# A change to a kernel

A Trainium2 kernel in raw Bass. Each change is traced through the code before it is run; then its result is given, and at the end why.

## The inputs

The reference program's inputs, by name, type and shape:

~~~text
x: float32 [16, 512, 128]
adj: float32 [512, 512]
L0_gnn_alpha_train: float32 [512]
L0_gnn_w: float32 [128, 128]
L0_gnn_d: float32 [128]
L0_gnn_fc_in_w: float32 [128, 128]
L0_gnn_fc_in_b: float32 [128]
L1_gnn_W_lin: float32 [128, 128]
L1_gnn_W_val: float32 [128, 128]
L1_gnn_a: float32 [4, 32]
L1_gnn_W_out: float32 [128, 128]
L1_gnn_src: int32 [256]
L1_gnn_dst: int32 [256]
~~~

## The kernel

This version passes the check below. Parts that the changes do not touch are left out, as marked.

~~~python
from contextlib import ExitStack
from math import comb
import concourse.bass as bass
from concourse import mybir
ALU = mybir.AluOpType
ACT = mybir.ActivationFunctionType
AX_X = mybir.AxisListType.X
F32 = mybir.dt.float32
F32R = mybir.dt.float32r
I32 = mybir.dt.int32
U32 = mybir.dt.uint32
P = 128
STEPS = 8
DT = 1.0 / STEPS
POW = 3
LN_EPS = 1e-5
LOG_EPS = 1e-8
SLOPE = 0.2
FAR = -1e30
LEAST = -3e38
def gnn_two_layers(nc, x, adj, alpha, w, d, fc_w, fc_b, W_lin, W_val, a, W_out, src, dst, out):
    B, N, D = x.shape
    E = src.shape[0]
    HEADS, DH = a.shape
    NT = N // P
    ET = E // P
    GB = 4
    NG = B // GB
    W = GB * D
    GH = GB * HEADS
    BLOCKS = (STEPS + POW) // POW
    assert D == P and N == NT * P and E == 2 * P and NT == 4 and BLOCKS == 3 and W == 512
    with ExitStack() as ctx:
        def sb(name, shape, dt=F32, where=ctx):
            return where.enter_context(nc.sbuf_tensor(name, shape, dt))
        def sem(name):
            return ctx.enter_context(nc.semaphore(name))
        X = sb("X", [P, NG, GB, NT, D])
        MT = [sb(f"MT{j}_{k}", [P, NT, N], F32R) for j in (1, 2, 3) for k in ("hi", "lo")]
# ... lines 40 to 42 left out
        TB = sb("TB", [P, NT, D])
# ... lines 44 to 73 left out
        with ExitStack() as early:
            A = sb("A", [P, NT, N], F32, early)
# ... lines 76 to 118 left out
        def ztk(k):
            return zt[:, k * D:(k + 1) * D] if k < STEPS else feat[:, 3, :]
        def ccols(i):
            return small[:, 22 + POW * i:22 + POW * (i + 1)]
        bank = [ctx.enter_context(nc.psum_tensor(f"bank{i}", [P, 512], F32)) for i in range(8)]
        PV, PZ, PA, PL = bank[0:2], bank[2:4], bank[4:6], bank[6:8]
        names = """ld_adj ld_alpha ld_w ld_stack ld_cols ld_idx ld_l1 iota_done
# ... lines 126 to 129 left out
            x0_t x0_hi x0_lo v_mm v_hi v_lo z_mm z_hi z_lo a1_mm a1_sum c_hi c_lo a2_mm a2_out
            ln2_step ln2_var ln2_std h_t h_hi h_lo g_mm g_hi g_lo u_mm u_t u_lr q_mm q_cp e_mm
            soft_step e_shift e_exp attn_ready bc_mm av_f av_hi av_lo y_mm y_hi y_lo s_mm s_out stored
            """.split()
        S = type("Semaphores", (), {n: sem(n) for n in names})
# ... lines 135 to 137 left out
        def xg(g, b=None, t=None):
            v = X[:, bass.ds(g, 1), :, :, :]
            if t is None:
                return v[:, :, b, :, :].rearrange("p o t d -> p (o t) d")
            if b is None:
                return v[:, :, :, t, :].rearrange("p o b d -> p (o b) d")
            return v[:, :, b, t, :].rearrange("p o d -> p (o d)")
        def ht(t):
            return (lrt if t % 2 else xt)[:, :]
        def part(t):
            return slice(t * P, (t + 1) * P)
        block = ctx.enter_context(nc.Block())
        @block.sync
        def _(sp):
# ... lines 152 to 165 left out
            with sp.Fori(0, NG) as g:
                sp.wait_ge(S.s_out, g * NT + NT)
                sp.dma_start(out_d[bass.ds(g, 1)].rearrange("o p b t d -> (o p) b t d"),
                             X[:, bass.ds(g, 1), :, :, :].rearrange("p o b t d -> p (o b) t d")).then_inc(S.stored, 16)
# ... lines 170 to 188 left out
        def _(pe):
            def product(o, ah, al, bh, bl, start, stop):
                pe.matmul(o, ah, bh, start=start, stop=False)
                pe.matmul(o, ah, bl, start=False, stop=False)
                return pe.matmul(o, al, bh, start=False, stop=stop)
            def setup_features():
                pe.wait_ge(S.id_done, 1)
                pe.wait_ge(S.ld_w, 16)
                pe.transpose(PZ[0][:, 0:P], wraw[:, 0, :], ident[:, :]).then_inc(S.r_mm, 1)
                pe.wait_ge(S.r_sb, 2)
                pe.matmul(PZ[0][:, P:2 * P], wTd, wT, start=True, stop=True).then_inc(S.r_mm, 1)
            def setup_power(i):
                if i == 1:
                    pe.wait_ge(S.ld_stack, 32)
                    pe.wait_ge(S.r_sb, 3)
                else:
                    pe.wait_ge(S.st_sb, i - 1)
                pe.matmul(PZ[1][:, 0:2 * D + 1], R, stack[:, i - 1, :], start=True, stop=True).then_inc(S.st_mm, 1)
            def setup_transposes():
                for c in range(NT):
                    if c == 0:
                        pe.wait_ge(S.m_done, NT)
                    for t in range(NT):
                        mm = pe.transpose((PV + PA)[c][:, part(t)], Mf[:, t, c, :], ident[:, :])
                    mm.then_inc(S.mt_mm, 1)
            def setup_square(j, inh, inl):
                pe.wait_ge(S.m_lo, 1)
                pe.wait_ge(S.mt_lo, NT * (j - 1))
                for c in range(NT):
                    for t in range(NT):
                        mm = product((PV + PA)[c][:, :], Mh[:, t, c, :], Ml[:, t, c, :], inh[:, t, :], inl[:, t, :],
                                     t == 0, t == NT - 1)
                    mm.then_inc(S.mt_mm, 1)
            def setup_z():
                for k in range(STEPS + 1):
                    if k == 0:
                        pe.wait_ge(S.zt_done, 1)
                    if k >= 2:
                        pe.wait_ge(S.zk_lo, k - 1)
                    pe.transpose(PZ[k % 2][:, 0:P], ztk(k), ident[:, :]).then_inc(S.zt_mm, 1)
            def setup_weights():
                pe.wait_ge(S.ld_l1, 48)
                for i in range(3):
                    mm = pe.transpose(PL[0][:, part(i)], wraw[:, 1 + i, :], ident[:, :])
                mm.then_inc(S.w_mm3, 1)
            def setup_bias():
                pe.wait_ge(S.tb_step, 3)
                pe.wait_ge(S.w_lo, 1)
                pe.wait_ge(S.mt_lo, 2 * NT)
                n = 0
                for j, parts in enumerate(([onesr[:, :]], [M1h, M1l], [M2h, M2l])):
                    for m in parts:
                        for t in range(NT if j else 1):
                            rhs = m[:, t, :] if j else onesr[:, :]
                            mm = pe.matmul(PL[0][:, :], rowsel[:, j, :], rhs, start=(n == 0), stop=(n == 4 * NT))
                            n += 1
                mm.then_inc(S.tb_mm, 1)
                for i in range(BLOCKS):
                    mm = pe.transpose(PL[1][0:POW, part(i)], ccols(i), ident[:, :])
                mm.then_inc(S.tb_mm, 1)
                pe.wait_ge(S.u_sb, 2)
                for t in range(NT):
                    if t >= 2:
                        pe.wait_ge(S.bb_sb, t - 1)
                    pe.matmul(PL[t % 2][:, 0:BLOCKS * D], urow[:, part(t)], crow[:, :], start=True, stop=True).then_inc(S.tb_mm, 1)
                pe.wait_ge(S.mt_lo, 3 * NT)
                for r in range(2):
                    pe.wait_ge(S.tb_lo, r + 1)
                    for t in range(NT):
                        for m in range(NT):
                            mm = product(PL[r][:, part(t)], M3h[:, m, part(t)], M3l[:, m, part(t)],
                                         tbh[:, m, :], tbl[:, m, :], m == 0, m == NT - 1)
                    mm.then_inc(S.tb_mm, 1)
            def setup_edges():
                pe.wait_ge(S.ed_step, 5)
                pe.wait_ge(S.tb_out, 1)
                for s in range(2):
                    for t in range(ET):
                        mm = pe.matmul(PL[0][:, s * E:(s + 1) * E], ecolb[:, s, t, :], perm[:, t, :], start=(t == 0), stop=(t == ET - 1))
                for r in range(ET):
                    for t in range(ET):
                        mm = pe.matmul(PL[1][:, 2 * r:2 * r + 2], perm[:, t, part(r)], colf[:, t, :], start=(t == 0), stop=(t == ET - 1))
                mm.then_inc(S.ed_mm, 1)
            def setup_logs():
                pe.wait_ge(S.ed_log, 2)
                for t in range(ET):
                    mm = pe.matmul(PL[0][0:GH, part(t)], logb[:, t, :], ident[:, :], start=True, stop=True)
                mm.then_inc(S.lg_mm, 1)
            def powers(g, b):
                n = g * GB + b
                pe.wait_ge(S.x0_lo, n + 1)
                xs = b % 2
                for j in range(POW):
                    i = g * (GB * POW) + (b * POW + j)
                    o = PV[(b * POW + j) % 2]
                    first = type(g) is int and g == 0 and b == 0
                    if not (first and j < 2):
                        pe.wait_ge(S.v_lo, i - 1)
                    if first and j < 2:
                        pe.wait_ge(S.mt_lo, 3 * NT)
                    for t in range(NT):
                        if j == 0:
                            pe.matmul(o[:, part(t)], x0h[:, xs, t, :], identr[:, :], start=True, stop=False)
                            mm = pe.matmul(o[:, part(t)], x0l[:, xs, t, :], identr[:, :], start=False, stop=True)
                        else:
                            mh, ml = (M1h, M1l) if j == 1 else (M2h, M2l)
                            mm = product(o[:, :], x0h[:, xs, t, :], x0l[:, xs, t, :], mh[:, t, :], ml[:, t, :],
                                         t == 0, t == NT - 1)
                    mm.then_inc(S.v_mm, 1)
            def blocks(g, b):
                for t in range(NT):
                    i = g * (GB * NT) + (b * NT + t)
                    if t == 0:
                        pe.wait_ge(S.v_lo, g * (GB * POW) + (b * POW + POW))
                    if type(g) is int and g == 0 and b == 0 and t < 2:
                        pe.wait_ge(S.zk_lo, STEPS + 1)
                    else:
                        pe.wait_ge(S.z_lo, i - 1)
                    o = PZ[t % 2][:, 0:BLOCKS * D]
                    for j in range(POW):
                        mm = product(o, Vh[:, b % 2, j, part(t)], Vl[:, b % 2, j, part(t)], Zh[:, j, :], Zl[:, j, :],
                                     j == 0, j == POW - 1)
                    mm.then_inc(S.z_mm, 1)
            def cube(g, t, stage):
                if stage == 1:
                    if t == 0:
                        pe.wait_ge(S.z_lo, g * (GB * NT) + GB * NT)
                        if not (type(g) is int and g == 0):
                            pe.wait_ge(S.av_f, g * 2)
                    if t >= 2:
                        pe.wait_ge(S.a1_sum, g * NT + (t - 1))
                    bh, bl = B2h, B2l
                else:
                    if t == 0:
                        pe.wait_ge(S.c_lo, g * NT + NT)
                    if t >= 2:
                        pe.wait_ge(S.a2_out, g * NT + (t - 1))
                    bh, bl = Ch, Cl
                for m in range(NT):
                    mm = product(PA[t % 2][:, :], M3h[:, m, part(t)], M3l[:, m, part(t)], bh[:, m, :], bl[:, m, :],
                                 m == 0, m == NT - 1)
                mm.then_inc(S.a1_mm if stage == 1 else S.a2_mm, 1)
            def gather(g, b):
                if b == 0:
                    pe.wait_ge(S.h_lo, g * NT + NT)
                if b < 2:
                    pe.wait_ge(S.s_out, g * NT)
                elif b == 2:
                    pe.wait_ge(S.u_lr, g * 2 + 1)
                else:
                    pe.wait_ge(S.q_cp, g * 2 + 1)
                o = PL[b % 2][:, :]
                for t in range(NT):
                    pe.matmul(o, Ch[:, t, part(b)], gat[:, t, :], start=(t == 0), stop=False)
                    mm = pe.matmul(o, Cl[:, t, part(b)], gat[:, t, :], start=False, stop=(t == NT - 1))
                mm.then_inc(S.g_mm, 1)
            def project(g, p):
                pe.wait_ge(S.g_lo, g * GB + (2 * p + 2))
                product(PL[0][:, :], linh[:, :], linl[:, :], Gh[:, :, 0:E], Gl[:, :, 0:E], True, True).then_inc(S.u_mm, 1)
                product(PL[1][:, :], valh[:, :], vall[:, :], Gh[:, :, E:2 * E], Gl[:, :, E:2 * E], True, True).then_inc(S.q_mm, 1)
            def scores(g, p):
                pe.wait_ge(S.u_lr, g * 2 + (p + 1))
                if p == 0:
                    pe.wait_ge(S.a2_out, g * NT + NT)
                for b in range(2 * p, 2 * p + 2):
                    mm = pe.matmul(PA[0][0:GH, 0:E], apad[:, b, :], lr[:, (b % 2) * E:(b % 2 + 1) * E],
                                   start=(b == 0), stop=(b == GB - 1))
                mm.then_inc(S.e_mm, 1)
            def spread(g, p):
                if p == 0:
                    pe.wait_ge(S.attn_ready, g + 1)
                for b in range(2 * p, 2 * p + 2):
                    mm = pe.matmul(PA[1 - p][:, (b % 2) * E:(b % 2 + 1) * E], sel[:, b, :], sm[1][:, :], start=True, stop=True)
                mm.then_inc(S.bc_mm, 1)
            def project_out(g, p):
                pe.wait_ge(S.av_lo, g * 2 + (p + 1))
                if p == 0:
                    pe.wait_ge(S.u_lr, g * 2 + 2)
                    pe.wait_ge(S.q_cp, g * 2 + 2)
                for t in range(ET):
                    for b in range(2 * p, 2 * p + 2):
                        mm = product(PL[t][:, part(b)], avh[:, b % 2, part(t)], avl[:, b % 2, part(t)],
                                     outh[:, :], outl[:, :], True, True)
                mm.then_inc(S.y_mm, 1)
            def scatter(g, t):
                if t == 0:
                    pe.wait_ge(S.y_lo, g * ET + ET)
                if t >= 2:
                    pe.wait_ge(S.s_out, g * NT + (t - 1))
                for r in range(ET):
                    pe.matmul(PL[t % 2][:, :], scat[:, r, part(t)], Gh[:, r, :], start=(r == 0), stop=False)
                    mm = pe.matmul(PL[t % 2][:, :], scat[:, r, part(t)], Gl[:, r, :], start=False, stop=(r == ET - 1))
                mm.then_inc(S.s_mm, 1)
            def first_body():
                powers(0, 0)
                powers(0, 1)
                setup_z()
                blocks(0, 0)
                powers(0, 2)
                setup_bias()
                blocks(0, 1)
                powers(0, 3)
                setup_edges()
                blocks(0, 2)
                blocks(0, 3)
                setup_logs()
                pe.wait_ge(S.ed_done, 2)
                for stage in (1, 2):
                    for t in range(NT):
                        cube(0, t, stage)
            def body(g):
                l = g - 1
                powers(g, 0)
                powers(g, 1)
                gather(l, 0)
                gather(l, 1)
                blocks(g, 0)
                project(l, 0)
                powers(g, 2)
                scores(l, 0)
                gather(l, 2)
                gather(l, 3)
                blocks(g, 1)
                project(l, 1)
                powers(g, 3)
                scores(l, 1)
                blocks(g, 2)
                spread(l, 0)
                blocks(g, 3)
                spread(l, 1)
                project_out(l, 0)
                cube(g, 0, 1)
                cube(g, 1, 1)
                project_out(l, 1)
                cube(g, 2, 1)
                cube(g, 3, 1)
                scatter(l, 0)
                scatter(l, 1)
                cube(g, 0, 2)
                scatter(l, 2)
                scatter(l, 3)
                for t in range(1, NT):
                    cube(g, t, 2)
            setup_features()
            setup_power(1)
            setup_transposes()
            for i in range(2, STEPS + 1):
                setup_power(i)
            setup_square(2, M1h, M1l)
            setup_weights()
            setup_square(3, M2h, M2l)
            first_body()
            with pe.Fori(1, NG - 1) as g:
                body(g)
            body(NG - 1)
            l = NG - 1
            for p in range(2):
                gather(l, 2 * p)
                gather(l, 2 * p + 1)
                project(l, p)
                scores(l, p)
            for p in range(2):
                spread(l, p)
                project_out(l, p)
            for t in range(NT):
                scatter(l, t)
        @block.scalar
        def _(act):
            def copy(o, i):
                return act.activation(o, i, ACT.Copy)
            def x0_round(g, b):
                n = g * GB + b
                act.wait_ge(S.x0_t, n + 1)
                if not (type(g) is int and g == 0 and b < 2):
                    act.wait_ge(S.v_mm, n * POW - POW)
                act.activation(x0h[:, b % 2, :, :].rearrange("p t d -> p (t d)"), xt[:, :], ACT.Relu).then_inc(S.x0_hi, 1)
            def powers(g, b):
                n = g * GB + b
                for j in range(POW):
                    act.wait_ge(S.v_mm, g * (GB * POW) + (b * POW + j + 1))
                    if j == 0 and not (type(g) is int and g == 0 and b < 2):
                        act.wait_ge(S.z_mm, n * NT - NT)
                    copy(Vh[:, b % 2, j, :], PV[(b * POW + j) % 2][:, :]).then_inc(S.v_hi, 1)
            def blocks(g, b):
                for t in range(NT):
                    act.wait_ge(S.z_mm, g * (GB * NT) + (b * NT + t + 1))
                    if b == 0 and t == 0:
                        if type(g) is int and g == 0:
                            act.wait_ge(S.mt_mm, 3 * NT)
                            act.wait_ge(S.tb_step, 2)
                            act.wait_ge(S.zt_done, 1)
                        else:
                            act.wait_ge(S.c_lo, g * NT)
                            act.wait_ge(S.a1_mm, g * NT)
                    copy(B1[:, t, part(b)], PZ[t % 2][:, D:2 * D])
                    copy(B2h[:, t, part(b)], PZ[t % 2][:, 2 * D:3 * D]).then_inc(S.z_hi, 1)
            def middle(g, t):
                act.wait_ge(S.a1_sum, g * NT + (t + 1))
                if t == 0 and not (type(g) is int and g == 0):
                    act.wait_ge(S.g_mm, g * GB)
                copy(Ch[:, t, :], B1[:, t, :]).then_inc(S.c_hi, 1)
            def second_norm(g):
                act.wait_ge(S.ln2_var, g + 1)
                act.activation(lnw[:, 4, :], lnw[:, 3, :], ACT.Sqrt).then_inc(S.ln2_std, 1)
                for t in range(NT):
                    act.wait_ge(S.h_t, g * NT + (t + 1))
                    if t == 0:
                        act.wait_ge(S.a2_mm, g * NT + NT)
                    act.activation(Ch[:, t, :], ht(t), ACT.Relu).then_inc(S.h_hi, 1)
            def gather(g, b):
                act.wait_ge(S.g_mm, g * GB + (b + 1))
                if b == 0 and not (type(g) is int and g == 0):
                    act.wait_ge(S.s_mm, g * NT)
                if b == 2:
                    act.wait_ge(S.q_mm, g * 2 + 1)
                copy(Gh[:, b % 2, :], PL[b % 2][:, :]).then_inc(S.g_hi, 1)
            def project(g, p):
                act.wait_ge(S.u_mm, g * 2 + (p + 1))
                if not (type(g) is int and g == 0 and p == 0):
                    act.wait_ge(S.u_lr, g * 2 + p)
                act.activation(lrt[:, :], PL[0][:, :], ACT.Copy, scale=SLOPE).then_inc(S.u_t, 1)
                act.wait_ge(S.q_mm, g * 2 + (p + 1))
                if p == 0 and not (type(g) is int and g == 0):
                    act.wait_ge(S.av_lo, g * 2)
                copy(vv[:, 2 * p:2 * p + 2, :].rearrange("p b e -> p (b e)"), PL[1][:, :]).then_inc(S.q_cp, 1)
            def exponent(g):
                act.wait_ge(S.e_shift, g + 1)
                act.activation(sm[2][:, :], sm[1][:, :], ACT.Exp).then_inc(S.e_exp, 1)
            def weigh(g, p):
                act.wait_ge(S.av_f, g * 2 + (p + 1))
                if not (type(g) is int and g == 0 and p == 0):
                    act.wait_ge(S.y_mm, g * 2 + p)
                copy(avh[:, :, :].rearrange("p b e -> p (b e)"),
                     vv[:, 2 * p:2 * p + 2, :].rearrange("p b e -> p (b e)")).then_inc(S.av_hi, 1)
            def edge_out(g, t):
                if t == 0:
                    act.wait_ge(S.y_mm, g * 2 + 2)
                copy(Gh[:, t, :], PL[t][:, :]).then_inc(S.y_hi, 1)
            def setup():
                act.wait_ge(S.ld_alpha, 16)
                act.activation(small[:, 16:16 + NT], small[:, 0:NT], ACT.Sigmoid).then_inc(S.sig_done, 1)
                act.wait_ge(S.m_done, NT)
                copy(Mh[:, :, :, :].rearrange("p t c q -> p (t c q)"), Mf[:, :, :, :].rearrange("p t c q -> p (t c q)")).then_inc(S.m_hi, 1)
                for c in range(NT):
                    act.wait_ge(S.mt_mm, c + 1)
                    copy(M1h[:, c, :], (PV + PA)[c][:, :]).then_inc(S.mt_hi, 1)
                act.wait_ge(S.ln1_var, 1)
                act.activation(lnw[:, 4, :], lnw[:, 3, :], ACT.Sqrt).then_inc(S.ln1_std, 1)
                for j, m in ((1, M2h), (2, M3h)):
                    for c in range(NT):
                        act.wait_ge(S.mt_mm, NT * j + c + 1)
                        copy(m[:, c, :], (PV + PA)[c][:, :]).then_inc(S.mt_hi, 1)
                    if j == 1:
                        act.wait_ge(S.w_mm3, 1)
                        for i, m3 in enumerate((linh, valh, outh)):
                            copy(m3[:, :], PL[0][:, part(i)]).then_inc(S.w_hi, 1)
                        for g in range(1, NG):
                            act.wait_ge(S.ln1_var, g + 1)
                            act.activation(lnw[:, 4, :], lnw[:, 3, :], ACT.Sqrt).then_inc(S.ln1_std, 1)
                        x0_round(0, 0)
                        x0_round(0, 1)
            def setup_z():
                for k in range(STEPS + 1):
                    act.wait_ge(S.zt_mm, k + 1)
                    copy(Zh[:, k % POW, part(k // POW)], PZ[k % 2][:, 0:P]).then_inc(S.zk_hi, 1)
            def setup_bias():
                act.wait_ge(S.tb_mm, 1)
                copy(urow, PL[0][0:POW, :]).then_inc(S.u_sb, 1)
                act.wait_ge(S.tb_mm, 2)
                copy(crow[:, :], PL[1][0:POW, 0:BLOCKS * D]).then_inc(S.u_sb, 1)
                for t in range(NT):
                    act.wait_ge(S.tb_mm, 3 + t)
                    copy(bb[:, t, :], PL[t % 2][:, 0:BLOCKS * D]).then_inc(S.bb_sb, 1)
                act.wait_ge(S.bb_sb, NT)
                copy(tbh[:, :, :], bb[:, :, 2 * D:3 * D]).then_inc(S.tb_hi, 1)
                act.wait_ge(S.tb_step, 4)
                copy(tbh[:, :, :], TB[:, :, :]).then_inc(S.tb_hi, 1)
            def setup_logs():
                act.wait_ge(S.ed_log, 1)
                act.activation(picked[:, :], picked[:, :], ACT.Ln).then_inc(S.ed_pick, 1)
            def first_body():
                powers(0, 0)
                x0_round(0, 2)
                powers(0, 1)
                x0_round(0, 3)
                setup_z()
                blocks(0, 0)
                powers(0, 2)
                x0_round(1, 0)
                setup_bias()
                blocks(0, 1)
                powers(0, 3)
                x0_round(1, 1)
                blocks(0, 2)
                blocks(0, 3)
                setup_logs()
                for t in range(NT):
                    middle(0, t)
                second_norm(0)
            def body(g, last):
                l = g - 1
                powers(g, 0)
                x0_round(g, 2)
                powers(g, 1)
                x0_round(g, 3)
                gather(l, 0)
                gather(l, 1)
                blocks(g, 0)
                project(l, 0)
                powers(g, 2)
                if not last:
                    x0_round(g + 1, 0)
                gather(l, 2)
                gather(l, 3)
                blocks(g, 1)
                project(l, 1)
                powers(g, 3)
                if not last:
                    x0_round(g + 1, 1)
                exponent(l)
                blocks(g, 2)
                weigh(l, 0)
                blocks(g, 3)
                weigh(l, 1)
                middle(g, 0)
                middle(g, 1)
                for t in range(ET):
                    edge_out(l, t)
                middle(g, 2)
                middle(g, 3)
                second_norm(g)
            setup()
# ... lines 621 to 635 left out
        def _(dve):
            def tt(o, x_, y_, op):
                return dve.tensor_tensor(o, x_, y_, op)
            def ts(o, x_, s1, s2, op0, op1=None):
                return dve.tensor_scalar(o, x_, s1, s2, op0, op1) if op1 is not None else dve.tensor_scalar(o, x_, s1, s2, op0)
            def stt(o, x_, s, y_, op0, op1):
                return dve.scalar_tensor_tensor(out=o, in0=x_, scalar=s, in1=y_, op0=op0, op1=op1)
            def low(o, v, hi):
                return tt(o, v, hi.bitcast(F32), ALU.subtract)
            def norm_small(g, count, step, var, std, mean_out, rstd_out):
                st = stats[:, :, :]
                me, ve, mo, vo = st[:, :, 1], st[:, :, 2], st[:, :, 4], st[:, :, 5]
                tt(lnw[:, 0, :], me, mo, ALU.add)
                tt(lnw[:, 1, :], me, mo, ALU.subtract)
                tt(lnw[:, 2, :], ve, vo, ALU.add).then_inc(step, 1)
                dve.wait_ge(step, count + 1)
                tt(lnw[:, 1, :], lnw[:, 1, :], lnw[:, 1, :], ALU.mult)
                ts(mean_out, lnw[:, 0, :], 0.5, None, ALU.mult).then_inc(step, 1)
                dve.wait_ge(step, count + 2)
                stt(lnw[:, 2, :], lnw[:, 1, :], D / 4.0, lnw[:, 2, :], ALU.mult, ALU.add).then_inc(step, 1)
                dve.wait_ge(step, count + 3)
                ts(lnw[:, 3, :], lnw[:, 2, :], 1.0 / D, LN_EPS, ALU.mult, ALU.add).then_inc(var, 1)
                dve.wait_ge(std, g + 1)
                dve.reciprocal(lnw[:, 5, :], lnw[:, 4, :]).then_inc(step, 1)
                dve.wait_ge(step, count + 4)
                tt(lnw[:, 0, :], lnw[:, 5, :], lnw[:, 5, :], ALU.mult).then_inc(step, 1)
                dve.wait_ge(step, count + 5)
                tt(lnw[:, 0, :], lnw[:, 0, :], lnw[:, 3, :], ALU.mult).then_inc(step, 1)
                dve.wait_ge(step, count + 6)
                ts(lnw[:, 0, :], lnw[:, 0, :], -0.5, 1.5, ALU.mult, ALU.add).then_inc(step, 1)
                dve.wait_ge(step, count + 7)
                tt(rstd_out, lnw[:, 5, :], lnw[:, 0, :], ALU.mult).then_inc(step, 1)
                dve.wait_ge(step, count + NORM_STEPS)
            NORM_STEPS = 8
            def first_norm(g):
                dve.wait_ge(x_loaded[g], 16)
                for b in range(GB):
                    for t in range(NT):
                        mm = dve.bn_stats(stats[:, b * NT + t, :], X[:, g, b, t, :])
                mm.then_inc(S.ln1_done, 1)
                dve.wait_ge(S.ln1_done, g + 1)
                n = GB * NT
                norm_small(g, g * NORM_STEPS, S.ln1_step, S.ln1_var, S.ln1_std,
                           mean1[:, g * n:(g + 1) * n], rstd1[:, g * n:(g + 1) * n])
            def x0_norm(g, b):
                n = g * GB + b
                if not (type(g) is int and n == 0):
                    dve.wait_ge(S.x0_lo, n)
                if b == 2 and not (type(g) is int and g == 0):
                    dve.wait_ge(S.h_lo, g * NT)
                for t in range(NT):
                    n = g * (GB * NT) + (b * NT + t)
                    mm = ts(xt[:, part(t)], xg(g, b, t), mean1[:, bass.ds(n, 1)], rstd1[:, bass.ds(n, 1)],
                            ALU.subtract, ALU.mult)
                mm.then_inc(S.x0_t, 1)
            def x0_low(g, b):
                dve.wait_ge(S.x0_hi, g * GB + (b + 1))
                stt(x0l[:, b % 2, :, :].rearrange("p t d -> p (t d)"), xt[:, :], 0.0,
                    x0h[:, b % 2, :, :].rearrange("p t d -> p (t d)").bitcast(F32), ALU.max, ALU.subtract).then_inc(S.x0_lo, 1)
            def powers(g, b):
                for j in range(POW):
                    dve.wait_ge(S.v_hi, g * (GB * POW) + (b * POW + j + 1))
                    low(Vl[:, b % 2, j, :], PV[(b * POW + j) % 2][:, :], Vh[:, b % 2, j, :]).then_inc(S.v_lo, 1)
            def blocks(g, b):
                for t in range(NT):
                    dve.wait_ge(S.z_hi, g * (GB * NT) + (b * NT + t + 1))
                    tt(xg(g, b, t), PZ[t % 2][:, 0:D], xg(g, b, t), ALU.add)
                    low(B2l[:, t, part(b)], PZ[t % 2][:, 2 * D:3 * D], B2h[:, t, part(b)]).then_inc(S.z_lo, 1)
            def middle_sum(g, t):
                dve.wait_ge(S.a1_mm, g * NT + (t + 1))
                tt(B1[:, t, :], PA[t % 2][:, :], B1[:, t, :], ALU.add).then_inc(S.a1_sum, 1)
            def middle_low(g, t):
                dve.wait_ge(S.c_hi, g * NT + (t + 1))
                low(Cl[:, t, :], B1[:, t, :], Ch[:, t, :]).then_inc(S.c_lo, 1)
            def first_layer(g, t):
                dve.wait_ge(S.a2_mm, g * NT + (t + 1))
                tt(xg(g, None, t), PA[t % 2][:, :].rearrange("p (b d) -> p b d", b=GB), xg(g, None, t), ALU.add).then_inc(S.a2_out, 1)
                dve.wait_ge(S.a2_out, g * NT + (t + 1))
                tt(xg(g, None, t), xg(g, None, t), TB[:, t:t + 1, :].to_broadcast([P, GB, D]), ALU.add).then_inc(S.tb_added, 1)
                dve.wait_ge(S.tb_added, g * NT + (t + 1))
                dve.memset(small[:, 31:32], 0.0)
                for b in range(GB):
                    mm = dve.bn_stats(stats[:, b * NT + t, :], xg(g, b, t))
                mm.then_inc(S.ln2_step, 1)
            def second_norm(g, x0_made):
                L2 = NT + NORM_STEPS
                dve.wait_ge(S.ln2_step, g * L2 + NT)
                norm_small(g, g * L2 + NT, S.ln2_step, S.ln2_var, S.ln2_std, small[:, 32:48], small[:, 48:64])
                for t in range(NT + 1):
                    if t < NT:
                        if t == 0:
                            dve.wait_ge(S.x0_lo, x0_made)
                        elif t == 1 and not (type(g) is int and g == 0):
                            dve.wait_ge(S.u_lr, g * 2)
                        elif t >= 2:
                            dve.wait_ge(S.h_lo, g * NT + (t - 1))
                        for b in range(GB):
                            n = b * NT + t
                            mm = ts(ht(t)[:, part(b)], xg(g, b, t), small[:, 32 + n:33 + n], small[:, 48 + n:49 + n],
                                    ALU.subtract, ALU.mult)
                        mm.then_inc(S.h_t, 1)
                    if t:
                        dve.wait_ge(S.h_hi, g * NT + t)
                        stt(Cl[:, t - 1, :], ht(t - 1), 0.0, Ch[:, t - 1, :].bitcast(F32),
                            ALU.max, ALU.subtract).then_inc(S.h_lo, 1)
            def gather(g, b):
                dve.wait_ge(S.g_hi, g * GB + (b + 1))
                low(Gl[:, b % 2, :], PL[b % 2][:, :], Gh[:, b % 2, :]).then_inc(S.g_lo, 1)
            def leaky(g, p):
                dve.wait_ge(S.u_t, g * 2 + (p + 1))
                if not (type(g) is int and g == 0 and p == 0):
                    dve.wait_ge(S.e_mm, g * 2 + p)
                tt(lr[:, :], PL[0][:, :], lrt[:, :], ALU.max).then_inc(S.u_lr, 1)
            SOFT = 6
            def scan(o, mask, v, first, op0, op1):
                return dve.tensor_tensor_scan(o, mask, v, first, op0, op1)
            def softmax(g):
                dve.wait_ge(S.e_mm, g * 2 + 2)
                tt(sm[0][:, :], PA[0][0:GH, 0:E], lgrow[:, :], ALU.add).then_inc(S.soft_step, 1)
                dve.wait_ge(S.soft_step, g * SOFT + 1)
                scan(sm[1][:, :], far[:, 0:E], sm[0][:, :], LEAST, ALU.add, ALU.max).then_inc(S.soft_step, 1)
                dve.wait_ge(S.soft_step, g * SOFT + 2)
                scan(sm[2][:, ::-1], far[:, 1:E + 1][:, ::-1], sm[1][:, ::-1], LEAST, ALU.add, ALU.max).then_inc(S.soft_step, 1)
                dve.wait_ge(S.soft_step, g * SOFT + 3)
                tt(sm[1][:, :], sm[0][:, :], sm[2][:, :], ALU.subtract).then_inc(S.e_shift, 1)
            def softmax_end(g):
                dve.wait_ge(S.e_exp, g + 1)
                scan(sm[0][:, :], same[:, 0:E], sm[2][:, :], 0.0, ALU.mult, ALU.add).then_inc(S.soft_step, 1)
                dve.wait_ge(S.soft_step, g * SOFT + 4)
                scan(sm[1][:, ::-1], same[:, 1:E + 1][:, ::-1], sm[0][:, ::-1], 0.0, ALU.mult, ALU.max).then_inc(S.soft_step, 1)
                dve.wait_ge(S.soft_step, g * SOFT + 5)
                dve.reciprocal(sm[0][:, :], sm[1][:, :]).then_inc(S.soft_step, 1)
                dve.wait_ge(S.soft_step, g * SOFT + 6)
                tt(sm[1][:, :], sm[2][:, :], sm[0][:, :], ALU.mult).then_inc(S.attn_ready, 1)
            def weigh(g, p):
                dve.wait_ge(S.bc_mm, g * 2 + (p + 1))
                v = vv[:, 2 * p:2 * p + 2, :].rearrange("p b e -> p (b e)")
                tt(v, PA[1 - p][:, :], v, ALU.mult).then_inc(S.av_f, 1)
            def weigh_low(g, p):
                dve.wait_ge(S.av_hi, g * 2 + (p + 1))
                low(avl[:, :, :].rearrange("p b e -> p (b e)"), vv[:, 2 * p:2 * p + 2, :].rearrange("p b e -> p (b e)"),
                    avh[:, :, :].rearrange("p b e -> p (b e)")).then_inc(S.av_lo, 1)
            def edge_out(g, t):
                dve.wait_ge(S.y_hi, g * ET + (t + 1))
                low(Gl[:, t, :], PL[t][:, :], Gh[:, t, :]).then_inc(S.y_lo, 1)
            def second_layer(g, t):
                dve.wait_ge(S.s_mm, g * NT + (t + 1))
                tt(xg(g, None, t), PL[t % 2][:, :].rearrange("p (b d) -> p b d", b=GB), xg(g, None, t), ALU.add).then_inc(S.s_out, 1)
            def setup():
                dve.wait_ge(S.iota_done, 8)
                ts(ident[:, :], idgrid, 0.0, None, ALU.is_equal).then_inc(S.id_done, 1)
                ts(stack[:, 0, D:2 * D], idgrid, 0.0, None, ALU.is_equal).then_inc(S.r_sb, 1)
                ts(identr[:, :], idgrid, 0.0, None, ALU.is_equal)
                dve.wait_ge(S.sig_done, 1)
                ts(scol_col[:, :], small[:, 16:16 + NT], DT / 2, None, ALU.mult)
                ts(ccol[:, :], small[:, 16:16 + NT], -DT / 2, 1.0 - DT, ALU.mult, ALU.add).then_inc(S.m_step, 1)
                dve.wait_ge(S.ld_cols, 32)
                ts(small[:, 20:21], small[:, 4:5], 0.0, 1.0, ALU.max, ALU.min).then_inc(S.z_step, 1)
                dve.wait_ge(S.r_mm, 1)
                dve.wait_ge(S.z_step, 1)
                ts(wTd, PZ[0][:, 0:P], small[:, 20:21], DT, ALU.mult, ALU.mult)
                dve.tensor_copy(wT, PZ[0][:, 0:P]).then_inc(S.r_sb, 1)
                dve.wait_ge(S.m_step, 1)
                dve.wait_ge(S.ld_adj, 16)
                for t in range(NT):
                    m = Mf[:, t, :, :].rearrange("p c q -> p (c q)")
                    ts(m, nodegrid, nodecol[:, t:t + 1], ccol[:, t:t + 1], ALU.is_equal, ALU.mult).then_inc(S.m_step, 1)
                for t in range(NT):
                    dve.wait_ge(S.m_step, 2 + t)
                    stt(Mf[:, t, :, :], A[:, t, :].rearrange("p (q c) -> p c q", c=NT), scol_col[:, t:t + 1],
                        Mf[:, t, :, :], ALU.mult, ALU.add).then_inc(S.m_done, 1)
                dve.wait_ge(S.r_mm, 2)
                dve.tensor_copy(R, PZ[0][:, P:2 * P]).then_inc(S.r_sb, 1)
                dve.wait_ge(S.st_mm, 1)
                dve.tensor_copy(stack[:, 1, :], PZ[1][:, 0:2 * D + 1]).then_inc(S.st_sb, 1)
                for c in range(NT):
                    dve.wait_ge(S.mt_hi, c + 1)
                    low(M1l[:, c, :], (PV + PA)[c][:, :], M1h[:, c, :]).then_inc(S.mt_lo, 1)
                dve.wait_ge(S.m_hi, 1)
                low(Ml[:, :, :, :].rearrange("p t c q -> p (t c q)"), Mf[:, :, :, :].rearrange("p t c q -> p (t c q)"),
                    Mh[:, :, :, :].rearrange("p t c q -> p (t c q)")).then_inc(S.m_lo, 1)
                for i in range(2, STEPS + 1):
                    dve.wait_ge(S.st_mm, i)
                    dve.tensor_copy(stack[:, i, :], PZ[1][:, 0:2 * D + 1]).then_inc(S.st_sb, 1)
                first_norm(0)
                for c in range(NT):
                    dve.wait_ge(S.mt_hi, NT + c + 1)
                    low(M2l[:, c, :], (PV + PA)[c][:, :], M2h[:, c, :]).then_inc(S.mt_lo, 1)
                dve.wait_ge(S.w_hi, 3)
                for i, (lo_, hi_) in enumerate(((linl, linh), (vall, valh), (outl, outh))):
                    mm = low(lo_[:, :], PL[0][:, part(i)], hi_[:, :])
                mm.then_inc(S.w_lo, 1)
                for g in range(1, NG):
                    first_norm(g)
                x0_norm(0, 0)
                x0_low(0, 0)
                x0_norm(0, 1)
                x0_low(0, 1)
                for c in range(NT):
                    dve.wait_ge(S.mt_hi, 2 * NT + c + 1)
                    low(M3l[:, c, :], (PV + PA)[c][:, :], M3h[:, c, :]).then_inc(S.mt_lo, 1)
            def setup_zt():
                dve.wait_ge(S.st_sb, STEPS)
                n = 1
                for k in range(STEPS + 1):
                    last = ts(ztk(k), stack[:, STEPS - k, 0:D], float(comb(STEPS, k)), None, ALU.mult)
                    if k == STEPS:
                        last.then_inc(S.z_step, 1)
                n += 1
                for i in range(STEPS):
                    dve.wait_ge(S.z_step, n)
                    for k in range(STEPS - i):
                        last = stt(ztk(k), stack[:, i, D:2 * D], DT * comb(i + k, k), ztk(k), ALU.mult, ALU.add)
                    last.then_inc(S.z_step if i < STEPS - 1 else S.zt_done, 1)
                    n += 1
                for k in range(STEPS + 1):
# ... lines 852 to 854 left out
            def setup_z():
                for k in range(STEPS + 1):
                    dve.wait_ge(S.zk_hi, k + 1)
                    low(Zl[:, k % POW, part(k // POW)], PZ[k % 2][:, 0:P], Zh[:, k % POW, part(k // POW)]).then_inc(S.zk_lo, 1)
            def setup_ones():
                dve.wait_ge(S.tb_step, 1)
                dve.memset(onesr[:, :].bitcast(F32), 1.0)
                for j in range(POW):
                    mm = dve.memset(rowsel[:, j, :].bitcast(F32), 0.0)
                mm.then_inc(S.tb_step, 1)
                for j in range(POW):
                    if j == 0:
                        dve.wait_ge(S.tb_step, 2)
                    mm = dve.memset(rowsel[:, j, j:j + 1].bitcast(F32), 1.0 if j else 1.0 / P)
                mm.then_inc(S.tb_step, 1)
            def setup_bias():
                dve.wait_ge(S.tb_hi, 1)
                low(tbl[:, :, :], bb[:, :, 2 * D:3 * D], tbh[:, :, :]).then_inc(S.tb_lo, 1)
                dve.wait_ge(S.tb_mm, 3 + NT)
                tt(TB[:, :, :], PL[0][:, :].rearrange("p (t d) -> p t d", t=NT), bb[:, :, D:2 * D], ALU.add).then_inc(S.tb_step, 1)
                dve.wait_ge(S.tb_hi, 2)
                low(tbl[:, :, :], TB[:, :, :], tbh[:, :, :]).then_inc(S.tb_lo, 1)
                dve.wait_ge(S.tb_mm, 4 + NT)
                tt(TB[:, :, :], PL[1][:, :].rearrange("p (t d) -> p t d", t=NT), bb[:, :, 0:D], ALU.add).then_inc(S.tb_out, 1)
# ... lines 879 to 925 left out
            def setup_logs():
                dve.wait_ge(S.ed_picked, 16 * ET)
                ts(picked[:, :], picked[:, :], LOG_EPS, None, ALU.add).then_inc(S.ed_log, 1)
                dve.wait_ge(S.ed_pick, 1)
                for t in range(ET):
                    mm = ts(logb[:, t, :], ident[:, 0:GH], 0.0, picked[:, t:t + 1], ALU.mult, ALU.add)
                mm.then_inc(S.ed_log, 1)
                dve.wait_ge(S.lg_mm, 1)
                dve.tensor_copy(lgrow[:, :], PL[0][0:GH, 0:E]).then_inc(S.ed_done, 1)
# ... lines 935 to 964 left out
            def body(g, last):
# ... lines 966 to 976 left out
                powers(g, 2)
                if not last:
                    x0_norm(g + 1, 0)
                    x0_low(g + 1, 0)
# ... lines 981 to 984 left out
                powers(g, 3)
                if not last:
                    x0_norm(g + 1, 1)
                    x0_low(g + 1, 1)
# ... lines 989 to 1011 left out
                for t in range(1, NT):
                    first_layer(g, t)
                second_norm(g, NG * GB if last else g * GB + (GB + 2))
            setup()
            setup_zt()
# ... lines 1017 to 1035 left out
def kernel(x, adj, L0_gnn_alpha_train, L0_gnn_w, L0_gnn_d, L0_gnn_fc_in_w, L0_gnn_fc_in_b,
# ... lines 1037 to 1045 left out
    for name, value in given.items():
        v = np.ascontiguousarray(value)
        arrays[f"in_{name}"] = v
        args.append(nc.dram_tensor(f"in_{name}", v.shape, mybir.dt.from_np(v.dtype), kind="ExternalInput").ap())
    out = nc.dram_tensor("out", arrays["in_x"].shape, F32, kind="ExternalOutput").ap()
# ... lines 1051 to 1053 left out
~~~

## The check

Each version is built for the chip and then run in the instruction-level simulator with its race detector on. The run must end, and the outputs must be finite and agree with the reference within bounds. A version can fail by a data race, a semaphore race, a deadlock, NaN or inf, wrong values, a read of memory that it has not written, or a refusal by the build. The simulator fills memory that was never written with NaN and refuses most reads of bytes that still belong to an earlier tile. The race detector takes semaphore waits and drains, with what follows from them, as order. Queue order serves between TensorE's matmuls and transposes, except in the row-tile case below; on another engine it does not order a compute instruction's write after an earlier compute instruction's read, whatever the distance. It also counts as data races, when nothing orders them, two engines on one PSUM bank and 32-partition quadrant, reads included; two matmuls from different row tiles of one tiling mode into one bank and quadrant; and two Pool instructions in which different Q7 cores both read or both write the same 16 partitions, the cores being counted from each operand's start partition. A wait on an engine's compute instruction covers its earlier compute instructions. Most reads of SBUF or PSUM bytes last written under another tensor's name are refused, padding included.

## Change 1, to the kernel above

~~~diff
--- before.py
+++ after.py
@@ -331,9 +331,7 @@
             def gather(g, b):
                 if b == 0:
                     pe.wait_ge(S.h_lo, g * NT + NT)
-                if b < 2:
-                    pe.wait_ge(S.s_out, g * NT)
-                elif b == 2:
+                if b == 2:
                     pe.wait_ge(S.u_lr, g * 2 + 1)
                 else:
                     pe.wait_ge(S.q_cp, g * 2 + 1)
@@ -497,27 +495,21 @@
                     act.activation(Ch[:, t, :], ht(t), ACT.Relu).then_inc(S.h_hi, 1)
             def gather(g, b):
                 act.wait_ge(S.g_mm, g * GB + (b + 1))
-                if b == 0 and not (type(g) is int and g == 0):
-                    act.wait_ge(S.s_mm, g * NT)
                 if b == 2:
                     act.wait_ge(S.q_mm, g * 2 + 1)
                 copy(Gh[:, b % 2, :], PL[b % 2][:, :]).then_inc(S.g_hi, 1)
             def project(g, p):
                 act.wait_ge(S.u_mm, g * 2 + (p + 1))
-                if not (type(g) is int and g == 0 and p == 0):
-                    act.wait_ge(S.u_lr, g * 2 + p)
                 act.activation(lrt[:, :], PL[0][:, :], ACT.Copy, scale=SLOPE).then_inc(S.u_t, 1)
                 act.wait_ge(S.q_mm, g * 2 + (p + 1))
-                if p == 0 and not (type(g) is int and g == 0):
-                    act.wait_ge(S.av_lo, g * 2)
                 copy(vv[:, 2 * p:2 * p + 2, :].rearrange("p b e -> p (b e)"), PL[1][:, :]).then_inc(S.q_cp, 1)
             def exponent(g):
                 act.wait_ge(S.e_shift, g + 1)
                 act.activation(sm[2][:, :], sm[1][:, :], ACT.Exp).then_inc(S.e_exp, 1)
             def weigh(g, p):
                 act.wait_ge(S.av_f, g * 2 + (p + 1))
-                if not (type(g) is int and g == 0 and p == 0):
-                    act.wait_ge(S.y_mm, g * 2 + p)
+                if p == 1:
+                    act.wait_ge(S.y_mm, g * 2 + 1)
                 copy(avh[:, :, :].rearrange("p b e -> p (b e)"),
                      vv[:, 2 * p:2 * p + 2, :].rearrange("p b e -> p (b e)")).then_inc(S.av_hi, 1)
             def edge_out(g, t):
@@ -743,8 +735,6 @@
                 low(Gl[:, b % 2, :], PL[b % 2][:, :], Gh[:, b % 2, :]).then_inc(S.g_lo, 1)
             def leaky(g, p):
                 dve.wait_ge(S.u_t, g * 2 + (p + 1))
-                if not (type(g) is int and g == 0 and p == 0):
-                    dve.wait_ge(S.e_mm, g * 2 + p)
                 tt(lr[:, :], PL[0][:, :], lrt[:, :], ALU.max).then_inc(S.u_lr, 1)
             SOFT = 6
             def scan(o, mask, v, first, op0, op1):
~~~

### Trace

1. The diff, in order.
   - PE `gather`: the three-way test becomes `if b == 2` with an `else`; semaphores `s_out`, `u_lr`, `q_cp`; banks `PL[0]`, `PL[1]`.
   - ACT `gather`: the `s_mm` wait goes; buffer `Gh`.
   - ACT `project`: the `u_lr` wait (buffer `lrt`) and the `av_lo` wait (buffer `vv`) go.
   - ACT `weigh`: the `y_mm` wait stays only for `p == 1`; buffer `avh`.
   - DVE `leaky`: the `e_mm` wait goes; buffer `lr`.
   - No shape, allocation or operand changes.

2. PE `gather`, which branch does each `b` take? Before, `b < 2` waited on `s_out`, `b == 2` on `u_lr`, and only `b == 3` on `q_cp`. The `elif` has become a plain `if b == 2:`, and its `else:` now holds `pe.wait_ge(S.q_cp, g * 2 + 1)` for b = 0, 1 and 3. So two waits were not merely dropped: b = 0 and b = 1 gained a wait on `q_cp`.

3. Can that wait be met? The first call is in PE `body(g)` with g = 1, l = 0: `gather(l, 0)`. It waits `h_lo >= 4`, then `q_cp >= 0 * 2 + 1 = 1`. The printed increment of `q_cp` is in ACT `project`: `copy(vv[...], PL[1][:, :]).then_inc(S.q_cp, 1)`. For its first increment, ACT `project(0, 0)` must pass `act.wait_ge(S.u_mm, 1)` and `act.wait_ge(S.q_mm, 1)`.

4. Who raises `u_mm` and `q_mm`? PE `project(l, 0)` does, with `.then_inc(S.u_mm, 1)` and `.then_inc(S.q_mm, 1)`. In PE `body` the order is `powers(g, 0)`, `powers(g, 1)`, `gather(l, 0)`, `gather(l, 1)`, `blocks(g, 0)`, `project(l, 0)`. The PE stream is stopped at the wait inside `gather(0, 0)`, so `project(0, 0)` behind it is never issued. The Trainium skill's PSUM page says matmuls start and complete in program order; its TensorE page limits reordering to pulling LDWEIGHTS ahead. Neither brings the later product past the wait.

5. Could ACT get to its copy by another route? ACT `body` calls `gather(l, 0)` first, which waits `g_mm >= 1`; PE raises that only after the matmuls of `gather(0, 0)`. ACT is therefore stopped even before `project(l, 0)`. The cycle is PE on `q_cp`, ACT on `g_mm`, with `g_mm` behind the PE wait.

6. Could `q_cp` already be 1 from the first graph group? PE `first_body` ends with `cube(0, t, stage)` and calls no `project`; ACT `first_body` ends with `second_norm(0)` and calls none either. Both are printed. Lines 621 to 635 on ACT are left out, but they follow `setup()` in the ACT program; the PE calls that would feed an earlier ACT `project` are all printed, and none comes before `gather(0, 0)`. So `u_mm` is 0 on arrival, and `q_cp` stays 0.

7. A middle trip and the last, if reached: l = 1 would ask for `q_cp >= 3`, while groups before it supply 2, one per `project(0, p)`. For l = NG - 1 the request is 2l + 1 against 2l supplied. The wait is one too high on every trip for b = 0 and 1. For b = 3 it is as before: `project(l, 0)` has been issued by then.

8. ACT `gather` without `s_mm`: does the copy into `Gh` overwrite what `scatter(l-1, t)` still reads? The copy waits `g_mm` for group l, raised by PE matmuls queued after those scatters, and a wait on a compute instruction covers the earlier compute instructions of that engine. This order is kept.

9. ACT `project` without `u_lr`: is `lrt` still being read by `leaky`? For p = 1, `u_mm` comes after PE `gather(g, 2)`, which still waits `u_lr >= 2g + 1`. For p = 0, PE `scores(g-1, 1)` waited `u_lr >= 2g`. Without `av_lo`, `vv` is protected through PE `project_out(g-1, 1)`, which waits `av_lo >= 2g` and stands before the `q_mm` product.

10. ACT `weigh` for p = 0: are the reads of `avh` by `project_out(g-1, 1)` done? `av_f` follows DVE `weigh`, which waits `bc_mm` from `spread(g, 0)`, queued on PE behind that product. For p = 1, `y_mm >= 2g + 1` is the same value as before.

11. DVE `leaky` without `e_mm`: `lr` is read by `scores`. For p = 1, `u_t` follows ACT `project(g, 1)`, which follows `u_mm` from a PE product after `scores(g, 0)`. For p = 0 the product comes after `scores(g-1, 1)`. Those readers are covered by the chain.

12. Removed `s_out` wait for `PL` at b = 0, 1: its cover would rest on DVE order in the partly left-out `body`, through `h_lo`. At l = 0 the removed value was 0, so nothing was lost on the trip where PE stops.

13. Weighing: the removed waits on ACT and DVE are implied by longer chains, and the `s_out` removal matters only on a later trip. The new `q_cp` wait at b = 0 asks for an increment that lies behind itself in the PE program, on every schedule and at the first trip of `body`. Everything before it, `first_body` included, is untouched. The forecast is a hang: PE stopped on `q_cp >= 1`, ACT on `g_mm >= 1`.

Verdict before the run: it deadlocks (chance of passing: 2 in 100).

### Result

The version deadlocked.

~~~text
DeadlockException: Deadlock detected!
simulate(): machine quiescent with 39 timeline(s) still parked — deadlock:
  core 0 I-2335: parked on SemWait { wait: SyncWait { sync_type: semaphore, id: 171, ant_name: Some("g_mm"), wait_mode: sem_ge_reg, wait_value: None, wait_reg: Some("Activation_tmp_2332") }, receive_overhead_ns: 8 }
  core 0 I-3474: parked on SemWait { wait: SyncWait { sync_type: semaphore, id: 172, ant_name: Some("g_hi"), wait_mode: sem_ge_reg, wait_value: None, wait_reg: Some("DVE_tmp_3471") }, receive_overhead_ns: 7 }
  core 0 I-4256: parked on SemWait { wait: SyncWait { sync_type: semaphore, id: 96, ant_name: Some("barrier_Pool_Activation_PE_DVE_SP_gather"), wait_mode: sem_ge_imm, wait_value: Some(4), wait_reg: None }, receive_overhead_ns: 8 }
  core 0 I-4259: parked on SemWait { wait: SyncWait { sync_type: semaphore, id: 192, ant_name: Some("s_out"), wait_mode: sem_ge_reg, wait_value: None, wait_reg: Some("SP_tmp_77") }, receive_overhead_ns: 0 }
  core 0 I-933: parked on SemWait { wait: SyncWait { sync_type: semaphore, id: 178, ant_name: Some("q_cp"), wait_mode: sem_ge_reg, wait_value: None, wait_reg: Some("PE_tmp_930") }, receive_overhead_ns: 29 }
[cut]
~~~

## Trying a fix

Steps 2 to 7 of the trace found this fault: I-933 is PE parked on `q_cp`, and I-2335 is ACT parked on `g_mm`. The repair must confine the `q_cp` wait to b = 3, leaving b = 0 and 1 to `h_lo`.

~~~diff
--- before.py
+++ after.py
@@ -334,5 +334,5 @@
                 if b == 2:
                     pe.wait_ge(S.u_lr, g * 2 + 1)
-                else:
+                elif b == 3:
                     pe.wait_ge(S.q_cp, g * 2 + 1)
                 o = PL[b % 2][:, :]
~~~

With `elif b == 3:` the wait on `q_cp` again stands only behind `project(l, 0)`, so the cycle is gone. The new risk is `PL` at b = 0 and 1 without `s_out`. PE `h_lo` waits on the `second_norm` that ends DVE `body`; the `second_layer` calls of the preceding group likely stand above it, in left-out lines, and are then covered. The other removed waits have printed chains. Chance of passing: 90 in 100.

The patched version passed the check.

The pass confirms that the deadlock is gone and that the check finds no race in `PL` at b = 0 and 1 without `s_out`; no run was made on a chip. The patch cures the fault, adds no order and gives up no dropped wait. That `second_layer` stands above `second_norm` in DVE `body` was a guess at left-out lines, marked "likely"; the pass agrees with it.

## Why change 1 failed

The rule comes from the code: a wait cannot be met when its increment, here on ACT, needs work that lies behind the wait in its own stream. Before the change, the `b < 2` branch kept the first two gathers out of the `else:`. A chip would hang too, since the Trainium skill's page on debugging hangs lists unsatisfiable semaphore waits as a cause; that was not run.

The trace in hindsight. The forecast of a hang was right. Steps 2 to 5 decided it, and they hold; step 7 recounts correctly. Step 13 puts the increment itself behind the wait in the PE program; the increment is on ACT, and what lies behind the wait is the PE work that it needs.

Step 12 left the dropped `s_out` wait open because DVE `body` is partly left out. The patched version drops it too and passed, so the simulator found no fault there. The same pass agrees with steps 8 to 11 on the other removed waits. Step 6 mentioned the unseen ACT lines, but its finding rests on the printed PE calls.

To carry over. When a branch of an if/elif/else chain that holds semaphore waits is deleted, list which cases now reach the `else`, and check that the increment each one waits for, on whatever engine it stands, does not need work that lies behind that wait in the waiting engine's stream.
